# A change to a kernel

A Trainium2 kernel in Tile. Each change is traced through the code before it is run; then its result is given, and at the end why.

## The inputs

From the reference program:

~~~python
kernel_name = 'mk_gnn_preln_d1_gnn_r8_06bf6d'
_drawn_inputs = setup_inputs
def setup_inputs(seed: int=0):
    np.random.seed(seed)
    _w = jnp.asarray
    def _rec_inputs():
        import jax
        import jax.numpy as jnp
        _gk = jax.random.key(seed)
        x = -0.0003713 + 1 * jax.random.normal(jax.random.fold_in(_gk, 1), (12500, 256), jnp.float32)
        _s = jax.random.randint(jax.random.fold_in(_gk, 2), (100000,), 0, 12500, jnp.int32)
        _d = jax.random.randint(jax.random.fold_in(_gk, 3), (100000,), 0, 12500, jnp.int32)
        _loop = jnp.arange(12500, dtype=jnp.int32)
        src = jnp.concatenate([_s, _d, _loop])
        dst = jnp.concatenate([_d, _s, _loop])
        _o = jnp.argsort(dst, stable=True)
        src = src[_o]
        dst = dst[_o]
        edge_type_8 = jax.random.randint(jax.random.fold_in(_gk, 12), (212500,), 0, 8, jnp.int32)
        return (x, src, dst, edge_type_8)
    x, src, dst, edge_type_8 = _rec_inputs()
    def _L0_gnn_setup():
        import jax, jax.numpy as jnp
        import numpy as np
        N_NODES = 6250
        N_EDGES = 100000
        IN_FEAT = 256
        OUT_FEAT = 256
        NUM_RELS = 8
        ALPHA = 0.5
        key = jax.random.key(seed)
        k1, k2, k3, k4, k5, k6 = jax.random.split(key, 6)
        x = jax.random.normal(k1, (N_NODES, IN_FEAT), dtype=jnp.float32)
        edge_index = jax.random.randint(k2, (2, N_EDGES), 0, N_NODES, dtype=jnp.int64)
        edge_type = jax.random.randint(k3, (N_EDGES,), 0, NUM_RELS, dtype=jnp.int64)
        gain = float(np.sqrt(2.0))
        lim_w = gain * float(np.sqrt(6.0 / (IN_FEAT + OUT_FEAT)))
        weight = jax.random.uniform(k4, (NUM_RELS, IN_FEAT, OUT_FEAT), dtype=jnp.float32, minval=-lim_w, maxval=lim_w)
        loop_weight = jax.random.uniform(k5, (IN_FEAT, OUT_FEAT), dtype=jnp.float32, minval=-lim_w, maxval=lim_w)
        h_bias = jnp.zeros((OUT_FEAT,), dtype=jnp.float32)
        return {'edge_index': edge_index, 'x': x, 'edge_type': edge_type, 'weight': weight, 'h_bias': h_bias, 'loop_weight': loop_weight}
    _L0_gnn_all = _L0_gnn_setup()
    _L0_gnn_in = {k: v for k, v in _L0_gnn_all.items() if k in ('weight', 'h_bias', 'loop_weight')}
    del _L0_gnn_all
    return {'x': x, 'src': src, 'dst': dst, 'edge_type_8': edge_type_8, 'L0_gnn_weight': _L0_gnn_in['weight'], 'L0_gnn_h_bias': _L0_gnn_in['h_bias'], 'L0_gnn_loop_weight': _L0_gnn_in['loop_weight']}
def setup_inputs(seed=0):
    import zlib
    import numpy as np
    out = dict(_drawn_inputs(seed))
    spreads = {'L0_gnn_h_bias': (0.0, 0.31)}
    factors = {}
    for name, (base, spread) in spreads.items():
        noise = np.random.default_rng([zlib.crc32(name.encode()), seed]).standard_normal(out[name].shape)
        drawn = base * np.exp(spread * noise) if base else spread * noise
        out[name] = jnp.asarray(drawn.astype(out[name].dtype))
    for name, factor in factors.items():
        out[name] = (out[name] * factor).astype(out[name].dtype)
    return out
~~~

## The kernel

This version passes the check below.

~~~python
import dataclasses
from contextlib import ExitStack
import concourse.bass as bass
import concourse.tile as tile
from concourse import mybir
from concourse.masks import make_identity, make_lower_triangular
from concourse._compat import with_exitstack
F32 = mybir.dt.float32
BF16 = mybir.dt.bfloat16
I32 = mybir.dt.int32
AF = mybir.ActivationFunctionType
ALU = mybir.AluOpType
AX = mybir.AxisListType
PSUM = bass.MemoryType.PSUM
DRAM = bass.MemoryType.DRAM
SYNC_DEP = mybir.DependencyInfo(mybir.DependencyClass.Sync, mybir.DependencyReason.DATA)
DVE = mybir.EngineType.DVE
P = 128
EPS = 1e-5
ALPHA = 0.5
XG = 4
WIN = 16
GROUP = 128
SLOTS = 6
CLEARED = 3
RING = GROUP * SLOTS
MSGS = 41
AHEAD = 38
QUAD = 4
PAIR = 2
BATCH = 4
ROWS = 6
FIRST = 4
SPLIT = 5
LATE = 8
PREP = 30
REGS = 16
class Plan:
    def __init__(self, N, E):
        self.NT = NT = -(-E // P)
        slack = 6.5 * (E / 4) ** 0.5 / P + 1.0
        self.rate = rate = E / (N * P)
        self.low = [(1 / rate, -slack / rate), (1.1 / rate, -(2.0 + 0.1 * E / P) / rate)]
        self.high = [(1 / rate, slack / rate)]
        self.starts = list(range(0, N, GROUP))
        self.ends = self.starts[1:] + [N]
        self.NG = NG = len(self.starts)
        self.last = [
            min([NT - 1, *(int((e + 2 - b) / a) + 1 for a, b in self.low)]) for e in self.ends]
        self.last = [min(NT - 1, t + (PAIR - 1 - t) % PAIR) for t in self.last]
        self.last[-1] = NT - 1
        a, b = self.high[0]
        self.first = [max(0, int((s - WIN - 2 - b) / a) - 1) if s else 0 for s in self.starts]
def general_path(tc, x, src, dst, etype, bias, out, h32, w, wl, ident):
    nc = tc.nc
    N, D = x.shape
    E = src.shape[0]
    KC = D // P
    R = w.shape[2] // D
    with tc.tile_pool(name="gd", bufs=1, space=DRAM) as gd, \
            tc.tile_pool(name="gc", bufs=1) as gc, \
            tc.tile_pool(name="gs", bufs=1) as gs, \
            tc.tile_pool(name="gp", bufs=1, space=PSUM) as gp:
        hx = gd.tile([N * R, D], F32, name="hx")
        acc = gd.tile([N + P, D], F32, name="gacc")
        before = gc.tile([P, P], F32, name="before")
        make_lower_triangular(nc, before, val=1.0, diag=False)
        spare = gc.tile([P, 1], F32, name="spare")
        nc.gpsimd.iota(spare, pattern=[[0, 1]], base=N, channel_multiplier=1,
                       allow_small_or_imprecise_dtypes=True)
        bias_bc = gc.tile([P, D], F32, name="bias_bc")
        nc.sync.dma_start(
            bias_bc, bass.AP(tensor=bias.tensor, offset=bias.offset, ap=[[0, P], [1, D]]))
        def at(a, start, n):
            return a[start : start + n] if isinstance(start, int) else a[bass.ds(start, n)]
        def nodes(d0, n):
            hr = gs.tile([P, D], F32, name="g_hr")
            nc.sync.dma_start(hr[:n], at(h32, d0, n))
            xr = gs.tile([P, D], F32, name="g_xr")
            nc.sync.dma_start(xr[:n], at(x, d0, n))
            pt = gp.tile([P, KC, P], F32, name="g_pt")
            for c in range(KC):
                nc.tensor.transpose(pt[:, c, :n], hr[:n, c * P : (c + 1) * P], ident[:n, :n])
            ht = gs.tile([P, KC, P], F32, name="g_ht")
            nc.vector.tensor_copy(ht[:, :, :n], pt[:, :, :n])
            ph = gp.tile([P, D], F32, name="g_ph")
            for c in range(KC):
                nc.tensor.matmul(ph[:n], ht[:, c, :n], wl[:, c, :], start=(c == 0), stop=(c == KC - 1))
            nc.vector.tensor_add(xr[:n], xr[:n], ph[:n])
            nc.vector.tensor_add(xr[:n], xr[:n], bias_bc[:n])
            nc.sync.dma_start(at(acc, d0, n), xr[:n])
            hs = gs.tile([P, R, D], F32, name="g_hs")
            for r in range(R):
                pr = gp.tile([P, D], F32, name="g_pr")
                for c in range(KC):
                    nc.tensor.matmul(
                        pr[:n], ht[:, c, :n], w[:, c, r * D : (r + 1) * D],
                        start=(c == 0), stop=(c == KC - 1))
                nc.vector.tensor_copy(hs[:n, r, :], pr[:n])
            nc.sync.dma_start(
                at(hx.rearrange("(n r) d -> n r d", r=R), d0, n), hs[:n])
        def edges(e0, n):
            column = [[1, n], [1, 1]]
            c = {}
            for name, a in (("s", src), ("d", dst), ("t", etype)):
                i = gs.tile([P, 1], I32, name=f"g_{name}")
                nc.sync.dma_start(i[:n], at(a, e0, n).rearrange("(p q) -> p q", q=1))
                c[name] = gs.tile([P, 1], F32, name=f"g_{name}f")
                nc.vector.tensor_copy(c[name][:n], i[:n])
            row = gs.tile([P, P], I32, name="g_row")
            nc.sync.dma_start(row[:n, :n], at(dst, e0, n).unsqueeze(0).to_broadcast([n, n]))
            same = gs.tile([P, P], F32, name="g_same")
            nc.vector.tensor_copy(same[:n, :n], row[:n, :n])
            nc.vector.tensor_scalar(same[:n, :n], same[:n, :n], c["d"][:n], None, op0=ALU.is_equal)
            earlier = gs.tile([P, P], F32, name="g_earlier")
            nc.vector.tensor_mul(earlier[:n, :n], same[:n, :n], before[:n, :n])
            moved = gs.tile([P, 1], F32, name="g_moved")
            nc.vector.tensor_reduce(moved[:n], earlier[:n, :n], AX.X, ALU.max)
            away = gs.tile([P, 1], F32, name="g_away")
            nc.vector.tensor_sub(away[:n], spare[:n], c["d"][:n])
            nc.vector.tensor_mul(away[:n], away[:n], moved[:n])
            to = gs.tile([P, 1], I32, name="g_to")
            nc.vector.tensor_add(to[:n], away[:n], c["d"][:n])
            of = gs.tile([P, 1], I32, name="g_of")
            nc.vector.scalar_tensor_tensor(
                of[:n], c["s"][:n], float(R), c["t"][:n], op0=ALU.mult, op1=ALU.add)
            m = gs.tile([P, D], F32, name="g_m")
            nc.gpsimd.indirect_dma_start(
                out=m[:n], out_offset=None, in_=hx[:, :],
                in_offset=bass.IndirectOffsetOnAxis(ap=of[:n, 0:1], axis=0))
            ps = gp.tile([P, D], F32, name="g_ps")
            nc.tensor.matmul(ps[:n], same[:n, :n], m[:n], start=True, stop=True)
            ss = gs.tile([P, D], F32, name="g_ss")
            nc.vector.tensor_copy(ss[:n], ps[:n])
            nc.gpsimd.indirect_dma_start(
                out=acc[:, :], out_offset=bass.IndirectOffsetOnAxis(ap=to[:n, 0:1], axis=0),
                in_=ss[:n], in_offset=None, compute_op=ALU.add)
        for body, total in ((nodes, N), (edges, E)):
            if total // P:
                with tc.For_i(0, total // P * P, P) as i:
                    body(i, P)
            if total % P:
                body(total // P * P, total % P)
        nc.sync.dma_start(out, acc[:N])
@with_exitstack
def kernel_body(
    ctx: ExitStack,
    tc: tile.TileContext,
    x: bass.AP,
    src: bass.AP,
    dst: bass.AP,
    etype: bass.AP,
    weight: bass.AP,
    bias: bass.AP,
    loop_weight: bass.AP,
    out: bass.AP,
):
    nc = tc.nc
    N, D = x.shape
    E = src.shape[0]
    R = weight.shape[0]
    KC = D // P
    C = R * WIN
    assert C <= P and KC * C <= 512
    plan = Plan(N, E)
    NJ = N // P
    NM = NJ * P
    NR = N - NM
    NT = plan.NT
    NTF = E // P
    EL = E - (NT - 1) * P
    NB = -(-NT // P)
    scale = ALPHA**0.5
    loop_scale = (1.0 - ALPHA) ** 0.5
    dram = ctx.enter_context(tc.tile_pool(name="dram", bufs=1, space=DRAM))
    h32 = dram.tile([N, D], F32, name="h32")
    htab = dram.tile([N, 3 * D], BF16, name="htab")
    const = ctx.enter_context(tc.tile_pool(name="const", bufs=1))
    ident = const.tile([P, P], F32, name="ident")
    iota_i = const.tile([P, C], I32, name="iota_i")
    iota_f = const.tile([P, C], F32, name="iota_f")
    eps = const.tile([P, 1], F32, name="eps")
    ones = const.tile([P, 1], F32, name="ones")
    zero = const.tile([P, 1], F32, name="zero")
    bias_bc = const.tile([P, D], F32, name="bias_bc")
    w = const.tile([P, KC, R * D], F32, name="w")
    wl = const.tile([P, KC, D], F32, name="wl")
    gidx = const.tile([P, NB * P], I32, name="gidx")
    col = const.tile([P, NB * P], F32, name="col")
    low = const.tile([P, NB], F32, name="low")
    high = const.tile([P, NB], F32, name="high")
    counts = const.tile([P, NB], F32, name="counts")
    flag = const.tile([1, 1], I32, name="flag")
    NK = -(-N // RING)
    wraps = const.tile([P, NK], F32, name="wraps")
    def edges(t):
        return P if t < NTF else EL
    with ExitStack() as main:
        ring = main.enter_context(tc.tile_pool(name="ringp", bufs=1))
        acc = ring.tile([P, KC, R, RING + 2 * WIN], F32, name="acc")
        ep = main.enter_context(tc.tile_pool(name="ep", bufs=2))
        rowp = main.enter_context(tc.tile_pool(name="rowp", bufs=ROWS))
        splitp = main.enter_context(tc.tile_pool(name="splitp", bufs=2))
        small = main.enter_context(tc.tile_pool(name="small", bufs=4))
        msgs = main.enter_context(tc.tile_pool(name="msgs", bufs=MSGS))
        ohs = main.enter_context(tc.tile_pool(name="ohs", bufs=3))
        dense = main.enter_context(tc.tile_pool(name="dense", bufs=2))
        rows = main.enter_context(tc.tile_pool(name="rows", bufs=3))
        ps_e = main.enter_context(tc.tile_pool(name="ps_e", bufs=5, space=PSUM))
        ps_d = main.enter_context(tc.tile_pool(name="ps_d", bufs=1, space=PSUM))
        ps_o = main.enter_context(tc.tile_pool(name="ps_o", bufs=2, space=PSUM))
        msg, oh, offsets, kind = {}, {}, {}, {}
        added, zeroed = {}, {}
        state = {"h32": None, "htab": None}
        def load_indices(b):
            nat = {}
            for name, a, pad in (("s", src, 0), ("d", dst, -1), ("t", etype, 0)):
                n = ep.tile([P, P], I32, name=f"nat_{name}")
                full = min(P, NTF - b * P)
                if full < P:
                    nc.vector.memset(n, pad)
                e0 = b * P * P
                if full:
                    nc.sync.dma_start(
                        n[:full, :], a[e0 : e0 + full * P].rearrange("(p q) -> p q", q=P))
                if full < P and NTF < NT:
                    nc.sync.dma_start(
                        n[full : full + 1, :EL], a[NTF * P : E].rearrange("(p q) -> p q", p=1))
                nat[name] = n
            return nat
        def put(b, cols, dtype_f, to):
            pt = ps_d.tile([P, D], F32, tag="pt", name="ptr")
            nc.tensor.transpose(pt[:, :P], cols, ident)
            nc.vector.tensor_copy(to[:, b * P : (b + 1) * P], pt[:, :P])
        def sources(b, nat):
            sf = ep.tile([P, P], F32, name="sf")
            nc.vector.tensor_copy(sf, nat["s"])
            put(b, sf, I32, gidx)
        def columns(b, nat):
            base = small.tile([P, 1], F32, name="base")
            nc.vector.tensor_scalar(
                base, nat["d"][:, 0:1], low[:, b : b + 1], high[:, b : b + 1], op0=ALU.max, op1=ALU.min)
            rel = ep.tile([P, P], F32, name="rel")
            nc.vector.tensor_scalar(rel, nat["d"], base, None, op0=ALU.subtract)
            ok = ep.tile([P, P], F32, name="ok")
            nc.vector.tensor_scalar(ok, rel, 0.0, None, op0=ALU.is_ge)
            nc.vector.scalar_tensor_tensor(ok, rel, float(WIN), ok, op0=ALU.is_lt, op1=ALU.mult)
            nc.vector.scalar_tensor_tensor(rel, nat["t"], float(WIN), rel, op0=ALU.mult, op1=ALU.add)
            nc.vector.scalar_tensor_tensor(rel, rel, 1.0, ok, op0=ALU.add, op1=ALU.mult)
            nc.vector.tensor_reduce(counts[:, b : b + 1], ok, AX.X, ALU.add)
            put(b, rel, F32, col)
            return base
        def places(b, base):
            wrapped = small.tile([P, NK], F32, name="wrapped")
            nc.vector.tensor_scalar(wrapped, wraps, base, None, op0=ALU.is_lt)
            turns = small.tile([P, 1], F32, name="turns")
            nc.vector.tensor_reduce(turns, wrapped, AX.X, ALU.add)
            pos = small.tile([P, 1], F32, name="pos")
            nc.vector.scalar_tensor_tensor(pos, turns, float(-RING), base, op0=ALU.mult, op1=ALU.add)
            pt = ps_d.tile([P, D], F32, tag="pt", name="ptr")
            nc.tensor.transpose(pt[0:1, :P], pos, ident)
            offs = small.tile([1, P], I32, name="offs")
            nc.vector.tensor_copy(offs, pt[0:1, :P])
            return offs
        def verdict():
            count = small.tile([P, 1], F32, name="count")
            nc.vector.tensor_reduce(count, counts, AX.X, ALU.add)
            pc = ps_d.tile([P, D], F32, tag="pt", name="ptr")
            nc.tensor.matmul(pc[0:1, 0:1], count, ones, start=True, stop=True)
            nc.vector.tensor_scalar(flag, pc[0:1, 0:1], float(E), None, op0=ALU.not_equal)
            state["general"] = nc.values_load(flag[0:1, 0:1], min_val=0, max_val=1)
        place = {}
        def prepare(b):
            got = {}
            return [
                lambda: got.update(load_indices(b)),
                lambda: sources(b, got),
                lambda: got.update(base=columns(b, got)),
                lambda: place.update({b: places(b, got["base"])}),
            ] + [verdict] * (b == NB - 1)
        x_main = x[:NM].rearrange("(p j) d -> p j d", p=P)
        h_main = h32[:NM].rearrange("(p j) d -> p j d", p=P)
        t_main = htab[:NM].rearrange("(p j) d -> p j d", p=P)
        groups = [(j, min(XG, NJ - j), P) for j in range(0, NJ, XG)]
        if NR:
            groups.insert(1, (NJ, 1, NR))
        def moments(rows_, n, k, name):
            stats = small.tile([P, BATCH, 6], F32, name=f"{name}stats")
            mv = small.tile([P, BATCH, 2], F32, name=f"{name}mv")
            for j in range(k):
                nc.vector.bn_stats(stats[:n, j, :], rows_[j])
            for j in range(k):
                nc.vector.bn_aggr(mv[:n, j, :], stats[:n, j, :])
            rstd = small.tile([P, BATCH], F32, name=f"{name}rstd")
            nc.scalar.activation(rstd[:n, :k], mv[:n, :k, 1], AF.Sqrt, bias=eps[:n], scale=1.0)
            shift = small.tile([P, BATCH], F32, name=f"{name}shift")
            def after():
                nc.vector.reciprocal(rstd[:n, :k], rstd[:n, :k])
                nc.vector.scalar_tensor_tensor(
                    shift[:n, :k], mv[:n, :k, 0], -1.0, rstd[:n, :k], op0=ALU.mult, op1=ALU.mult)
                for j in range(k):
                    nc.scalar.activation(
                        rows_[j], rows_[j], AF.Relu, bias=shift[:n, j : j + 1], scale=rstd[:n, j : j + 1])
            return after
        xts = {}
        def load_rows(i):
            if i < len(groups):
                j0, nj, n = groups[i]
                xts[i] = rowp.tile([P, XG, D], F32, name="xt")
                if n == P:
                    nc.sync.dma_start(xts[i][:, :nj, :], x_main[:, j0 : j0 + nj, :])
                else:
                    nc.sync.dma_start(xts[i][:n, 0, :], x[NM:])
        def norm_rows(i):
            j0, nj, n = groups[i]
            xt = xts.pop(i)
            after = moments([xt[:n, j, :] for j in range(nj)], n, nj, "n_")
            def rest():
                after()
                if n == P:
                    nc.sync.dma_start(h_main[:, j0 : j0 + nj, :], xt[:, :nj, :])
                else:
                    nc.sync.dma_start(h32[NM:], xt[:n, 0, :])
                load_rows(i + ROWS - 2)
            return rest
        def load_split(i):
            if i < len(groups):
                j0, nj, n = groups[i]
                xts[i] = rowp.tile([P, XG, D], F32, name="xt")
                if n == P:
                    nc.sync.dma_start(xts[i][:, :nj, :], h_main[:, j0 : j0 + nj, :])
                else:
                    nc.sync.dma_start(xts[i][:n, 0, :], h32[NM:])
        def split_rows(i):
            j0, nj, n = groups[i]
            got = {}
            def parts(k):
                return got["ht"][:n, :nj, k * D : (k + 1) * D]
            def first():
                load_split(i + 2)
                got["xt"] = xts.pop(i)
                got["h"] = got["xt"][:n, :nj, :]
                got["ht"] = splitp.tile([P, XG, 3 * D], BF16, name="ht")
                nc.scalar.activation(parts(0), got["h"], AF.Copy)
            def second():
                nc.vector.tensor_sub(got["h"], got["h"], parts(0))
                nc.scalar.activation(parts(1), got["h"], AF.Copy)
            def third():
                nc.vector.tensor_sub(parts(2), got["h"], parts(1))
            def fourth():
                if n == P:
                    nc.sync.dma_start(t_main[:, j0 : j0 + nj, :], got["ht"][:, :nj, :])
                else:
                    nc.sync.dma_start(htab[NM:], got["ht"][:n, 0, :])
            return [first, second, third, fourth]
        def gather(t):
            n = edges(t)
            if t % QUAD:
                kind[t] = kind[t - 1]
            elif state["htab"] is not None and t >= state["htab"] + LATE:
                kind[t] = "split"
            elif state["h32"] is not None and t >= state["h32"] + LATE:
                kind[t] = "h"
            else:
                kind[t] = "x"
            table = {"split": htab, "h": h32, "x": x}[kind[t]]
            if kind[t] == "split":
                msg[t] = msgs.tile([P, 3 * D], BF16, tag="msg", name="msg")
            else:
                msg[t] = msgs.tile([P, D], F32, tag="msg", name="msg")
            nc.gpsimd.indirect_dma_start(
                out=msg[t][:n], out_offset=None, in_=table[:, :],
                in_offset=bass.IndirectOffsetOnAxis(ap=gidx[:n, t : t + 1], axis=0))
        def onehots(t):
            n = min(QUAD, NT - t)
            which = BF16 if kind[t] == "split" else F32
            o = ohs.tile([P, QUAD, C], which, tag="oh", name="oh")
            nc.vector.tensor_tensor(
                o[:, :n, :], iota_f.unsqueeze(1).to_broadcast([P, n, C]),
                col[:, t : t + n].unsqueeze(2).to_broadcast([P, n, C]), op=ALU.is_equal)
            for i in range(n):
                oh[t + i] = o[:, i, :]
        def load_offsets(t0):
            n = min(REGS, NT - t0)
            b, q = divmod(t0, P)
            _, vals = nc.values_load_multi_w_load_instructions(
                place[b][0:1, q : q + n], engines=[DVE], min_val=0, max_val=RING - 1,
                skip_runtime_bounds_check_because="clamped to the ring where it is computed")
            for i, v in enumerate(vals):
                offsets[t0 + i] = v
        def edge_sums(t):
            n = edges(t)
            m, o = msg.pop(t), oh.pop(t)
            K = 3 if kind[t] == "split" else 1
            if t % PAIR == 0:
                sums["ps"] = ps_e.tile([P, PAIR, KC, R, WIN], F32, name="ps")
            ps = sums["ps"][:, t % PAIR]
            for c in range(KC):
                for k in range(K):
                    nc.tensor.matmul(
                        ps[:, c].rearrange("p r d -> p (r d)"),
                        m[:n, k * D + c * P : k * D + (c + 1) * P], o[:n],
                        start=(k == 0), stop=(k == K - 1))
            return ps
        sums = {}
        order = RING + WIN
        def add_sums(t, ps):
            a = acc[:, :, :, bass.ds(offsets.pop(t), WIN)]
            a = dataclasses.replace(a, dep_tracking_offset=order)
            i = nc.vector.tensor_tensor(a, a, ps, op=ALU.add)
            added[t] = i.ins
            for g in range(1, plan.NG):
                if plan.first[g] == t:
                    assert not plan.first[g] or (g, "slot") in zeroed
                    for k in [k for k in zeroed if k[0] == g or k[1] == "wrap"]:
                        tc.add_manual_dep(
                            i.ins, zeroed.pop(k).name, SYNC_DEP, reason="columns are empty")
        def clear(g):
            s0 = plan.starts[g] % RING
            a = acc[:, :, :, s0 : s0 + GROUP].rearrange("p c r d -> p (c r) d")
            i = nc.scalar.activation(a, zero.unsqueeze(2).to_broadcast([P, KC * R, GROUP]), AF.Copy)
            zeroed[g, "slot"] = i.ins
        got = {}
        def group_ahead(g):
            d0, n = plan.starts[g], plan.ends[g] - plan.starts[g]
            def begin():
                got["h", g] = rows.tile([P, D], F32, name="hr")
                nc.sync.dma_start(got["h", g][:n], h32[d0 : d0 + n])
                got["x", g] = rows.tile([P, D], F32, name="xr")
                nc.sync.dma_start(got["x", g][:n], x[d0 : d0 + n])
            def own():
                pst = ps_d.tile([P, KC, P], F32, tag="pt", name="pst")
                for c in range(KC):
                    nc.tensor.transpose(
                        pst[:, c, :n], got["h", g][:n, c * P : (c + 1) * P], ident[:n, :n])
                got["self", g] = dense.tile([P, KC, GROUP], F32, name="self_t")
                nc.scalar.activation(got["self", g][:, :, :n], pst[:, :, :n], AF.Copy)
                xr = got["x", g]
                nc.vector.tensor_add(xr[:n], xr[:n], bias_bc[:n])
            return [(0.0, begin), (0.4, own)]
        def group_work(g):
            d0, n = plan.starts[g], plan.ends[g] - plan.starts[g]
            s0 = d0 % RING
            first_dep = [True]
            def wrap():
                i = nc.vector.tensor_add(
                    acc[:, :, :, 0:WIN], acc[:, :, :, 0:WIN], acc[:, :, :, RING : RING + WIN])
                tc.add_manual_dep(i.ins, added[plan.last[g]].name, SYNC_DEP, reason="sums complete")
                i = nc.vector.memset(acc[:, :, :, RING : RING + WIN], 0.0)
                zeroed[g, "wrap"] = i.ins
            def product(r, c):
                if (r, c) == (R, 0):
                    got["out", g] = ps_o.tile([P, D], F32, name="po")
                if r == R:
                    lhs, rhs = got["self", g][:, c, :n], wl[:, c, :]
                else:
                    lhs, rhs = acc[:, c, r, s0 : s0 + n], w[:, c, r * D : (r + 1) * D]
                i = nc.tensor.matmul(got["out", g][:n], lhs, rhs, start=(r == R and c == 0),
                                     stop=(r == R - 1 and c == KC - 1))
                if r < R and first_dep[0]:
                    first_dep[0] = False
                    tc.add_manual_dep(i.ins, added[plan.last[g]].name, SYNC_DEP, reason="sums complete")
            def finish():
                xr = got.pop(("x", g))
                nc.vector.tensor_add(xr[:n], xr[:n], got["out", g][:n])
                nc.sync.dma_start(out[d0 : d0 + n], xr[:n])
                if g + SLOTS < plan.NG:
                    clear(g + SLOTS)
            work = [(0.0, wrap)] if s0 == 0 and g else []
            for r in [R, *range(R)]:
                for c in range(KC):
                    work.append((0.55, lambda r=r, c=c: product(r, c)))
            work.append((0.0, finish))
            return work
        with tc.manual_schedule():
            load = prepare(0)
            load[0]()
            for i in range(ROWS - 2):
                load_rows(i)
            make_identity(nc, ident)
            nc.gpsimd.iota(iota_i, pattern=[[1, C]], base=1, channel_multiplier=0)
            tid = small.tile([P, NB], I32, name="tid")
            nc.gpsimd.iota(tid, pattern=[[P, NB]], base=0, channel_multiplier=1)
            for k in range(NK):
                nc.gpsimd.memset(wraps[:, k : k + 1], (k + 1) * RING - 0.5)
            nc.vector.memset(eps, EPS)
            nc.vector.memset(ones, 1.0)
            nc.vector.memset(zero, 0.0)
            load[1]()
            for t in range(min(AHEAD, NT)):
                gather(t)
            for bound, lines in ((low, plan.low), (high, plan.high)):
                whole = small.tile([P, NB], I32, name="whole")
                f = small.tile([P, NB], F32, name="bound_f")
                nc.vector.tensor_scalar(f, tid, *lines[0], op0=ALU.mult, op1=ALU.add)
                for a, b in lines[1:]:
                    other = small.tile([P, NB], F32, name="bound_o")
                    nc.vector.tensor_scalar(other, tid, a, b, op0=ALU.mult, op1=ALU.add)
                    nc.vector.tensor_max(f, f, other)
                nc.vector.tensor_scalar(
                    whole, f, 0.0, float(max(0, N - WIN)), op0=ALU.max, op1=ALU.min)
                nc.vector.tensor_copy(bound, whole)
            load[2]()
            nc.vector.tensor_copy(iota_f, iota_i)
            for f in load[3:]:
                f()
            nc.vector.memset(acc[:, :, :, RING:].rearrange("p c r d -> p (c r) d"), 0.0)
            for g in range(min(CLEARED, plan.NG)):
                clear(g)
            background = [(4 * (g - CLEARED), lambda g=g: clear(g))
                          for g in range(CLEARED, min(SLOTS, plan.NG))]
            done = {"norm": 0, "weights": False}
            def load_weights():
                nc.sync.dma_start(
                    bias_bc, bass.AP(tensor=bias.tensor, offset=bias.offset, ap=[[0, P], [1, D]]))
                for c in range(KC):
                    nc.sync.dma_start(
                        w[:, c, :].rearrange("p (r o) -> p r o", r=R),
                        weight[:, c * P : (c + 1) * P, :].rearrange("r p o -> p r o"))
                    nc.sync.dma_start(wl[:, c, :], loop_weight[c * P : (c + 1) * P, :])
            def scale_weights():
                for c in range(KC):
                    nc.scalar.mul(w[:, c, :], w[:, c, :], scale)
                    nc.scalar.mul(wl[:, c, :], wl[:, c, :], loop_scale)
                done["weights"] = True
            def norms_end(t):
                state["h32"] = t + AHEAD
                load_weights()
                load_split(0)
                load_split(1)
                background.append((t + 6, scale_weights))
                at = t + AHEAD + 1
                for i in range(len(groups)):
                    for k, f in enumerate(split_rows(i)):
                        background.append((at + 2 * k, f))
                    at += SPLIT
                background.append((at + 4, lambda: state.update(htab=at + 4 + AHEAD)))
                background.sort(key=lambda a: a[0])
            def blocks_ahead(t):
                if (t + AHEAD + PREP) % P == 0 and t + AHEAD + PREP < NT:
                    for k, f in enumerate(prepare((t + AHEAD + PREP) // P)):
                        background.append((t + 5 * k, f))
                    background.sort(key=lambda a: a[0])
            def batch(t):
                ts = [t + i for i in range(BATCH) if kind.get(t + i) == "x"]
                runs = [[i for i in ts if edges(i) == P], [i for i in ts if edges(i) < P]]
                return [moments([msg[i][: edges(i), :] for i in run], edges(run[0]), len(run), "e_")
                        for run in runs if run]
            queue = []
            waiting = []
            next_group = 0
            load_offsets(0)
            after = []
            for i in range(min(FIRST, len(groups) - 1)):
                after.append(norm_rows(i))
                if len(after) > 1:
                    after.pop(0)()
            done["norm"] = min(FIRST, len(groups) - 1)
            for t in range(0, 2 * BATCH, BATCH):
                after += batch(t)
                while len(after) > 1:
                    after.pop(0)()
            onehots(0)
            for t in range(NT):
                if t + AHEAD < NT:
                    gather(t + AHEAD)
                blocks_ahead(t)
                for f in after:
                    f()
                after = []
                if t % BATCH == BATCH - 1:
                    after = batch(t + 1 + BATCH)
                elif done["norm"] < len(groups):
                    for i in range(1 if NT > 400 else 20):
                        if done["norm"] < len(groups):
                            after.append(norm_rows(done["norm"]))
                            done["norm"] += 1
                    if NT <= 400:
                        for f in after:
                            f()
                        after = []
                    if done["norm"] == len(groups):
                        for f in after:
                            f()
                        after = []
                        norms_end(t)
                if t % QUAD == 1 and t + QUAD - 1 < NT:
                    onehots(t + QUAD - 1)
                if t % REGS == 0 and t + REGS < NT:
                    load_offsets(t + REGS)
                ps = edge_sums(t)
                while background and background[0][0] <= t:
                    background.pop(0)[1]()
                budget = total = 0.0
                for until, c, _ in queue:
                    total += c
                    budget = max(budget, total / max(1, until - t) + 1e-9)
                while queue and (budget > 0 or t >= queue[0][0]):
                    _, c, f = queue.pop(0)
                    budget -= c
                    f()
                waiting.append((t, ps))
                if len(waiting) == PAIR or t == NT - 1:
                    for one in waiting:
                        add_sums(*one)
                    waiting = []
                while (next_group < plan.NG and plan.last[next_group] <= t
                       and (done["weights"] or (NT <= 400 and done["norm"] == len(groups)))):
                    g = next_group
                    while background and NT <= 400:
                        background.pop(0)[1]()
                    until = plan.first[g + SLOTS] - 1 if g + SLOTS < plan.NG else NT - 1
                    work = [] if g else group_ahead(0)
                    work += group_work(g)
                    if g + 1 < plan.NG:
                        work[-8:-8] = group_ahead(g + 1)
                    for c, f in work:
                        queue.append((min(until, t + int(GROUP * plan.rate)), c, f))
                    next_group += 1
            while background:
                background.pop(0)[1]()
            while queue:
                queue.pop(0)[2]()
    with tc.If(state["general"]):
        general_path(tc, x, src, dst, etype, bias, out, h32, w, wl, ident)
_INS = ['x', 'src', 'dst', 'edge_type_8', 'L0_gnn_weight', 'L0_gnn_h_bias', 'L0_gnn_loop_weight']
def kernel(**inputs):
    import numpy as _np
    import concourse.bacc as _bacc
    import concourse.tile as _tile
    from concourse import mybir as _mybir
    from concourse.bass_utils import run_bass_kernel_spmd as _run
    nc = _bacc.Bacc("TRN2", target_bir_lowering=False, num_devices=1)
    arrays, args = {}, []
    for name in _INS:
        a = _np.ascontiguousarray(inputs[name])
        arrays[f"in_{name}_dram"] = a
        args.append(nc.dram_tensor(f"in_{name}_dram", a.shape, _mybir.dt.from_np(a.dtype), kind="ExternalInput").ap())
    shape = tuple(inputs["x"].shape)
    args.append(nc.dram_tensor("out_0_dram", shape, _mybir.dt.float32, kind="ExternalOutput").ap())
    with _tile.TileContext(nc) as tc:
        kernel_body(tc, *args)
    r = _run(nc, [arrays], core_ids=[0])
    return r.results[0]["out_0_dram"]
~~~

## The check

Each version is built for the chip and then run in the instruction-level simulator with its race detector on. The run must end, and the outputs must be finite and agree with the reference within bounds. A version can fail by a data race, a semaphore race, a deadlock, NaN or inf, wrong values, a read of memory that it has not written, or a refusal by the build. The simulator fills memory that was never written with NaN and refuses most reads of bytes that still belong to an earlier tile. Tile gives a tile its slot at its first write; tiles of one tag take their slots in the order in which the code first writes them, while other ready work may be reordered; a deadlock over slots is found when the kernel is built. The race detector takes semaphore waits and drains, with what follows from them, as order. Queue order serves between TensorE's matmuls and transposes, except in the row-tile case below; on another engine it does not order a compute instruction's write after an earlier compute instruction's read, whatever the distance. It also counts as data races, when nothing orders them, two engines on one PSUM bank and 32-partition quadrant, reads included; two matmuls from different row tiles of one tiling mode into one bank and quadrant; and two Pool instructions in which different Q7 cores both read or both write the same 16 partitions, the cores being counted from each operand's start partition. A wait on an engine's compute instruction covers its earlier compute instructions. Most reads of SBUF or PSUM bytes last written under another tensor's name are refused, padding included.

## Change 1, to the kernel above

~~~diff
--- before.py
+++ after.py
@@ -19,12 +19,12 @@
 EPS = 1e-5
 ALPHA = 0.5
 XG = 4
-WIN = 16
+WIN = 22
 GROUP = 128
 SLOTS = 6
 CLEARED = 3
 RING = GROUP * SLOTS
-MSGS = 41
+MSGS = 40
 AHEAD = 38
 QUAD = 4
 PAIR = 2
@@ -37,18 +37,19 @@
 REGS = 16
 class Plan:
     def __init__(self, N, E):
-        self.NT = NT = -(-E // P)
-        slack = 6.5 * (E / 4) ** 0.5 / P + 1.0
-        self.rate = rate = E / (N * P)
-        self.low = [(1 / rate, -slack / rate), (1.1 / rate, -(2.0 + 0.1 * E / P) / rate)]
+        self.NT = -(-E // P)
+        self.NU = NU = -(-self.NT // PAIR)
+        U = PAIR * P
+        slack = 6.5 * (E / 4) ** 0.5 / U + 1.0
+        self.rate = rate = E / (N * U)
+        self.low = [(1 / rate, -slack / rate), (1.1 / rate, -(1.5 + 0.1 * E / U) / rate)]
         self.high = [(1 / rate, slack / rate)]
         self.starts = list(range(0, N, GROUP))
         self.ends = self.starts[1:] + [N]
-        self.NG = NG = len(self.starts)
+        self.NG = len(self.starts)
         self.last = [
-            min([NT - 1, *(int((e + 2 - b) / a) + 1 for a, b in self.low)]) for e in self.ends]
-        self.last = [min(NT - 1, t + (PAIR - 1 - t) % PAIR) for t in self.last]
-        self.last[-1] = NT - 1
+            min([NU - 1, *(int((e + 2 - b) / a) + 1 for a, b in self.low)]) for e in self.ends]
+        self.last[-1] = NU - 1
         a, b = self.high[0]
         self.first = [max(0, int((s - WIN - 2 - b) / a) - 1) if s else 0 for s in self.starts]
 def general_path(tc, x, src, dst, etype, bias, out, h32, w, wl, ident):
@@ -161,7 +162,7 @@
     R = weight.shape[0]
     KC = D // P
     C = R * WIN
-    assert C <= P and KC * C <= 512
+    assert KC * C <= 512
     plan = Plan(N, E)
     NJ = N // P
     NM = NJ * P
@@ -169,7 +170,11 @@
     NT = plan.NT
     NTF = E // P
     EL = E - (NT - 1) * P
-    NB = -(-NT // P)
+    U = PAIR * P
+    NU = plan.NU
+    NUF = E // U
+    EU = E - NUF * U
+    NB = -(-NU // P)
     scale = ALPHA**0.5
     loop_scale = (1.0 - ALPHA) ** 0.5
     dram = ctx.enter_context(tc.tile_pool(name="dram", bufs=1, space=DRAM))
@@ -185,8 +190,8 @@
     bias_bc = const.tile([P, D], F32, name="bias_bc")
     w = const.tile([P, KC, R * D], F32, name="w")
     wl = const.tile([P, KC, D], F32, name="wl")
-    gidx = const.tile([P, NB * P], I32, name="gidx")
-    col = const.tile([P, NB * P], F32, name="col")
+    gidx = const.tile([P, NB * PAIR * P], I32, name="gidx")
+    col = const.tile([P, NB, PAIR, P], F32, name="col")
     low = const.tile([P, NB], F32, name="low")
     high = const.tile([P, NB], F32, name="high")
     counts = const.tile([P, NB], F32, name="counts")
@@ -195,14 +200,17 @@
     wraps = const.tile([P, NK], F32, name="wraps")
     def edges(t):
         return P if t < NTF else EL
+    def place_of(t):
+        u, i = divmod(t, PAIR)
+        return u // P, i, u % P
     with ExitStack() as main:
         ring = main.enter_context(tc.tile_pool(name="ringp", bufs=1))
         acc = ring.tile([P, KC, R, RING + 2 * WIN], F32, name="acc")
-        ep = main.enter_context(tc.tile_pool(name="ep", bufs=2))
+        ep = main.enter_context(tc.tile_pool(name="ep", bufs=1))
         rowp = main.enter_context(tc.tile_pool(name="rowp", bufs=ROWS))
         splitp = main.enter_context(tc.tile_pool(name="splitp", bufs=2))
         small = main.enter_context(tc.tile_pool(name="small", bufs=4))
-        msgs = main.enter_context(tc.tile_pool(name="msgs", bufs=MSGS))
+        msgs = main.enter_context(tc.tile_pool(name="msgs", bufs=MSGS // PAIR))
         ohs = main.enter_context(tc.tile_pool(name="ohs", bufs=3))
         dense = main.enter_context(tc.tile_pool(name="dense", bufs=2))
         rows = main.enter_context(tc.tile_pool(name="rows", bufs=3))
@@ -215,40 +223,41 @@
         def load_indices(b):
             nat = {}
             for name, a, pad in (("s", src, 0), ("d", dst, -1), ("t", etype, 0)):
-                n = ep.tile([P, P], I32, name=f"nat_{name}")
-                full = min(P, NTF - b * P)
+                n = ep.tile([P, U], I32, name=f"nat_{name}")
+                full = min(P, NUF - b * P)
                 if full < P:
                     nc.vector.memset(n, pad)
-                e0 = b * P * P
+                e0 = b * P * U
                 if full:
                     nc.sync.dma_start(
-                        n[:full, :], a[e0 : e0 + full * P].rearrange("(p q) -> p q", q=P))
-                if full < P and NTF < NT:
+                        n[:full, :], a[e0 : e0 + full * U].rearrange("(p q) -> p q", q=U))
+                if full < P and EU:
                     nc.sync.dma_start(
-                        n[full : full + 1, :EL], a[NTF * P : E].rearrange("(p q) -> p q", p=1))
+                        n[full : full + 1, :EU], a[NUF * U : E].rearrange("(p q) -> p q", p=1))
                 nat[name] = n
             return nat
-        def put(b, cols, dtype_f, to):
+        def put(cols, to):
             pt = ps_d.tile([P, D], F32, tag="pt", name="ptr")
-            nc.tensor.transpose(pt[:, :P], cols, ident)
-            nc.vector.tensor_copy(to[:, b * P : (b + 1) * P], pt[:, :P])
+            for i in range(PAIR):
+                nc.tensor.transpose(pt[:, i * P : (i + 1) * P], cols[:, i * P : (i + 1) * P], ident)
+            nc.vector.tensor_copy(to, pt[:, : PAIR * P])
         def sources(b, nat):
-            sf = ep.tile([P, P], F32, name="sf")
+            sf = ep.tile([P, U], F32, name="sf")
             nc.vector.tensor_copy(sf, nat["s"])
-            put(b, sf, I32, gidx)
+            put(sf, gidx[:, b * PAIR * P : (b + 1) * PAIR * P])
         def columns(b, nat):
             base = small.tile([P, 1], F32, name="base")
             nc.vector.tensor_scalar(
                 base, nat["d"][:, 0:1], low[:, b : b + 1], high[:, b : b + 1], op0=ALU.max, op1=ALU.min)
-            rel = ep.tile([P, P], F32, name="rel")
+            rel = ep.tile([P, U], F32, name="rel")
             nc.vector.tensor_scalar(rel, nat["d"], base, None, op0=ALU.subtract)
-            ok = ep.tile([P, P], F32, name="ok")
+            ok = ep.tile([P, U], F32, name="ok")
             nc.vector.tensor_scalar(ok, rel, 0.0, None, op0=ALU.is_ge)
             nc.vector.scalar_tensor_tensor(ok, rel, float(WIN), ok, op0=ALU.is_lt, op1=ALU.mult)
             nc.vector.scalar_tensor_tensor(rel, nat["t"], float(WIN), rel, op0=ALU.mult, op1=ALU.add)
             nc.vector.scalar_tensor_tensor(rel, rel, 1.0, ok, op0=ALU.add, op1=ALU.mult)
             nc.vector.tensor_reduce(counts[:, b : b + 1], ok, AX.X, ALU.add)
-            put(b, rel, F32, col)
+            put(rel, col[:, b, :, :].rearrange("p i u -> p (i u)"))
             return base
         def places(b, base):
             wrapped = small.tile([P, NK], F32, name="wrapped")
@@ -364,53 +373,68 @@
             else:
                 kind[t] = "x"
             table = {"split": htab, "h": h32, "x": x}[kind[t]]
-            if kind[t] == "split":
-                msg[t] = msgs.tile([P, 3 * D], BF16, tag="msg", name="msg")
-            else:
-                msg[t] = msgs.tile([P, D], F32, tag="msg", name="msg")
+            if t % PAIR == 0:
+                if kind[t] == "split":
+                    both = msgs.tile([P, PAIR, 3 * D], BF16, tag="msg", name="msg")
+                else:
+                    both = msgs.tile([P, PAIR, D], F32, tag="msg", name="msg")
+                for i in range(PAIR):
+                    msg[t + i] = both[:, i, :]
+            b, i, u = place_of(t)
+            at = (b * PAIR + i) * P + u
             nc.gpsimd.indirect_dma_start(
                 out=msg[t][:n], out_offset=None, in_=table[:, :],
-                in_offset=bass.IndirectOffsetOnAxis(ap=gidx[:n, t : t + 1], axis=0))
+                in_offset=bass.IndirectOffsetOnAxis(ap=gidx[:n, at : at + 1], axis=0))
         def onehots(t):
             n = min(QUAD, NT - t)
             which = BF16 if kind[t] == "split" else F32
-            o = ohs.tile([P, QUAD, C], which, tag="oh", name="oh")
-            nc.vector.tensor_tensor(
-                o[:, :n, :], iota_f.unsqueeze(1).to_broadcast([P, n, C]),
-                col[:, t : t + n].unsqueeze(2).to_broadcast([P, n, C]), op=ALU.is_equal)
+            o = ohs.tile([P, QUAD // PAIR, PAIR, C], which, tag="oh", name="oh")
+            b, _, u = place_of(t)
+            k = 0
+            for v, i in ((n // PAIR, PAIR), (1, n % PAIR)):
+                if v and i:
+                    cols = col[:, b, :i, u + k : u + k + v].rearrange("p i u -> p u i")
+                    nc.vector.tensor_tensor(
+                        o[:, k : k + v, :i, :],
+                        iota_f.unsqueeze(1).unsqueeze(1).to_broadcast([P, v, i, C]),
+                        cols.unsqueeze(3).to_broadcast([P, v, i, C]), op=ALU.is_equal)
+                    k += v
             for i in range(n):
-                oh[t + i] = o[:, i, :]
-        def load_offsets(t0):
-            n = min(REGS, NT - t0)
-            b, q = divmod(t0, P)
+                oh[t + i] = o[:, i // PAIR, i % PAIR, :]
+        def load_offsets(u0):
+            n = min(REGS, NU - u0)
+            b, q = divmod(u0, P)
             _, vals = nc.values_load_multi_w_load_instructions(
                 place[b][0:1, q : q + n], engines=[DVE], min_val=0, max_val=RING - 1,
                 skip_runtime_bounds_check_because="clamped to the ring where it is computed")
             for i, v in enumerate(vals):
-                offsets[t0 + i] = v
+                offsets[u0 + i] = v
         def edge_sums(t):
             n = edges(t)
             m, o = msg.pop(t), oh.pop(t)
             K = 3 if kind[t] == "split" else 1
             if t % PAIR == 0:
-                sums["ps"] = ps_e.tile([P, PAIR, KC, R, WIN], F32, name="ps")
-            ps = sums["ps"][:, t % PAIR]
+                bank = ps_e.tile([P, 512], F32, name="ps")
+                sums["ps"] = bank[:, : KC * C].rearrange("p (c r d) -> p c r d", c=KC, r=R)
+            ps = sums["ps"]
+            end = t == NT - 1 or t % PAIR == PAIR - 1
             for c in range(KC):
                 for k in range(K):
                     nc.tensor.matmul(
                         ps[:, c].rearrange("p r d -> p (r d)"),
                         m[:n, k * D + c * P : k * D + (c + 1) * P], o[:n],
-                        start=(k == 0), stop=(k == K - 1))
+                        start=(t % PAIR == 0 and c == 0 and k == 0),
+                        stop=(end and c == KC - 1 and k == K - 1))
             return ps
         sums = {}
         order = RING + WIN
-        def add_sums(t, ps):
-            a = acc[:, :, :, bass.ds(offsets.pop(t), WIN)]
+        def add_sums(u, ps):
+            a = acc[:, :, :, bass.ds(offsets.pop(u), WIN)]
             a = dataclasses.replace(a, dep_tracking_offset=order)
             i = nc.vector.tensor_tensor(a, a, ps, op=ALU.add)
-            added[t] = i.ins
+            added[u] = i.ins
             for g in range(1, plan.NG):
-                if plan.first[g] == t:
+                if plan.first[g] == u:
                     assert not plan.first[g] or (g, "slot") in zeroed
                     for k in [k for k in zeroed if k[0] == g or k[1] == "wrap"]:
                         tc.add_manual_dep(
@@ -537,8 +561,8 @@
                 background.append((at + 4, lambda: state.update(htab=at + 4 + AHEAD)))
                 background.sort(key=lambda a: a[0])
             def blocks_ahead(t):
-                if (t + AHEAD + PREP) % P == 0 and t + AHEAD + PREP < NT:
-                    for k, f in enumerate(prepare((t + AHEAD + PREP) // P)):
+                if (t + AHEAD + PREP) % U == 0 and t + AHEAD + PREP < NT:
+                    for k, f in enumerate(prepare((t + AHEAD + PREP) // U)):
                         background.append((t + 5 * k, f))
                     background.sort(key=lambda a: a[0])
             def batch(t):
@@ -547,7 +571,6 @@
                 return [moments([msg[i][: edges(i), :] for i in run], edges(run[0]), len(run), "e_")
                         for run in runs if run]
             queue = []
-            waiting = []
             next_group = 0
             load_offsets(0)
             after = []
@@ -586,8 +609,8 @@
                         norms_end(t)
                 if t % QUAD == 1 and t + QUAD - 1 < NT:
                     onehots(t + QUAD - 1)
-                if t % REGS == 0 and t + REGS < NT:
-                    load_offsets(t + REGS)
+                if t % (PAIR * REGS) == 0 and t // PAIR + REGS < NU:
+                    load_offsets(t // PAIR + REGS)
                 ps = edge_sums(t)
                 while background and background[0][0] <= t:
                     background.pop(0)[1]()
@@ -599,23 +622,22 @@
                     _, c, f = queue.pop(0)
                     budget -= c
                     f()
-                waiting.append((t, ps))
-                if len(waiting) == PAIR or t == NT - 1:
-                    for one in waiting:
-                        add_sums(*one)
-                    waiting = []
-                while (next_group < plan.NG and plan.last[next_group] <= t
+                u = t // PAIR
+                whole = t % PAIR == PAIR - 1 or t == NT - 1
+                if whole:
+                    add_sums(u, ps)
+                while (whole and next_group < plan.NG and plan.last[next_group] <= u
                        and (done["weights"] or (NT <= 400 and done["norm"] == len(groups)))):
                     g = next_group
                     while background and NT <= 400:
                         background.pop(0)[1]()
-                    until = plan.first[g + SLOTS] - 1 if g + SLOTS < plan.NG else NT - 1
+                    until = PAIR * plan.first[g + SLOTS] - 1 if g + SLOTS < plan.NG else NT - 1
                     work = [] if g else group_ahead(0)
                     work += group_work(g)
                     if g + 1 < plan.NG:
                         work[-8:-8] = group_ahead(g + 1)
                     for c, f in work:
-                        queue.append((min(until, t + int(GROUP * plan.rate)), c, f))
+                        queue.append((min(until, t + int(GROUP * plan.rate * PAIR)), c, f))
                     next_group += 1
             while background:
                 background.pop(0)[1]()
~~~

### Trace

1. Hunks in order.
   - Constants: `WIN` 22, `MSGS` 40. `Plan` now counts units of 256 edges.
   - The assert keeps only `KC * C <= 512`. `U`, `NU`, `NUF`, `EU` and `NB` are added or redefined.
   - `gidx` is `[P, NB*PAIR*P]` and `col` is `[P, NB, PAIR, P]`. `acc` widens with `WIN`.
   - `ep` gets bufs 1 with tiles `[P, U]`. `msgs` gets `MSGS // PAIR` slots of paired tiles.
   - `put` does two transposes. `gather`, `onehots` and `load_offsets` are re-indexed.
   - `edge_sums` accumulates a pair into one bank tile. `add_sums` runs per unit.
   - `blocks_ahead` and the main loop follow units.

2. Sizes. N=12500, E=212500, D=256, R=8, KC=2. NT=1661, NTF=1660, EL=20. U=256, NU=831, NUF=830, EU=20, NB=7. C=176 and KC*C=352, so the remaining assert holds.

3. Plan. Slack is 6.5*230.5/256+1=6.85 units and rate is 0.0664, so one unit covers about 15.06 nodes and slack is about 103 nodes. `first[2]`=7, `first[3]`=16, `first[6]`=41, `last[0]`=16. Are the clears early enough? Groups 0 to 2 are cleared up front. Groups 3 to 5 are cleared at t=0, 4 and 8, while unit 16 is added at t=33. Group 6 is cleared by `finish` of group 0, with deadline 2*41-1=81. Norms end near t=29 and weights are scaled six tiles later. This leaves room.

4. Windows. 22 nodes hold about 374 edges against 256 in a unit, which is generous. A miss sets `flag` and the general path replaces the output. The largest offset is 767 and 767+22=789, inside the 812 columns of `acc`.

5. `load_indices(6)`: full=830-768=62. Row 62 receives `a[212480:212500]`, and the memset fills the rest with pad. The -1 destinations give `rel` below 0, so `ok` is 0. All bytes read are written.

6. `put`: `pt` is `[P,256]` fp32, 1 KiB in one bank. The two transposes go to columns 0:128 and 128:256 and nothing accumulates between them. `gidx` column (b*2+i)*128+u equals `at = (b * PAIR + i) * P + u`. For t=1660, u=830, b=6 and column 12*128+62, the row filled in step 5. The indices agree.

7. `onehots`: is the operand legal? `cols` has free steps (1 over u, 128 over i, 0 over C), three free dims. The output is three dims at most. The Trainium skill's scalar-operand page names three 3-D patterns for this layout, and its SBUF page carries the partition count separately, so three free dims fit. For t=1660, n=1: the first pair of the loop has v=0 and is skipped, the second gives v=1, i=1. u is even at each quad start, so u+1 stays in the block.

8. `msgs` slots: at even t, `gather(t+38)` opens pair t/2+19. Pairs t/2 to t/2+18 are unread, 19 of them, and pair t/2-1 was consumed by `edge_sums` of t-1. Twenty slots suffice and the waited matmuls precede it in code. `kind` changes only at multiples of 4, so both halves of a pair agree. No cycle arises here.

9. PSUM group: `start` is set only for even t, c=0, k=0. Does c=1 of the even tile add onto an old sum? The skill's PSUM page says the first flag clears the bits of the whole 2 KiB bank in the written quadrants, so c=1 finds clear bits and overwrites. The odd tile then adds. The tile is `[P, 512]`, one whole bank, so no neighbour is cleared. t=1660 stands alone and `end` is true. The values come out right.

10. Offsets: `load_offsets(0)`, then at t=0 units 16 to 31, at t=32 units 32 to 47. At t=224 unit 128 is loaded. `prepare(1)` starts at t=188 and its `places` runs at 203, before 224; `sources` runs at 193, before the gather of tile 256 at t=218. The last load takes 15 units. The offsets' register pressure stays at 32 or fewer.

11. `ep` with bufs 1: do the three `nat_` tiles share one slot? Under a tag shared by variable name, the base version's last block (full=124) would memset the third tile on VectorE ahead of the copy that frees the first, a deadlock over its two slots. That version passes, so the tags follow the names, and there are six: `nat_s`, `nat_d`, `nat_t`, `sf`, `rel`, `ok`. Blocks are 256 tiles apart, so one slot each is enough for order.

12. SBUF total, bytes per partition, padded to 32.
   - const: ident 512, iotas 1408, eps/ones/zero 96, bias 1024, w 16384, wl 2048, gidx 7168, col 7168, low/high/counts 96, flag 32, wraps (NK=17) 96. Sum 36032.
   - acc: 16*812*4=51968. Running 88000.
   - ep: 6*1024=6144. 94144.
   - rowp: 6*4096=24576. 118720.
   - splitp: 2*6144=12288. 131008.
   - small: base, turns, pos, count 128; wrapped 96; offs 512; two moment sets 384; tid, whole, bound_f, bound_o 128. 1248*4=4992. 136000.
   - msgs: 20*3072=61440. 197440.
   - ohs: 4*176*4=2816, times 3 is 8448. 205888.
   - dense: 2*1024=2048. 207936.
   - rows: 3*2048=6144. 214080.

13. The limit: the skill's SBUF page gives 224 KiB less 16 KiB of descriptor scratch, about 208 KiB, 212992 bytes. The total is 1088 above it. Without any padding, `small` falls by 880 and const by 152, giving 213048, still 56 above.

14. Cross-check with the base. acc was 768 less, ohs 2304 less, gidx and col 1024 less, iotas 384 less; msgs was 1536 more, and the NB-sized tiles 608 more. That gives 211744, inside 212992 by 1248, consistent with its passing. The change adds 2336 net: halving `ep` bufs only cancels its doubled width, and `MSGS` 40 and 41 both give 20 slots.

15. Weighing. Logic, indices, slots and PSUM flags close. The space sum does not: `rows`, opened last among the SBUF pools inside `main`, finds too little left, which is met at build time before any instruction runs. The residual doubt is the exact usable limit, given only as approximate. The forecast is a refusal for lack of SBUF space.

Verdict before the run: the build refuses it (chance of passing: 30 in 100).

### Result

The version was refused by the build.

~~~text
ValueError: Not enough space for pool "rows" with 6 kb per partition, max_allocated=0 in MemoryType.SB. There was 4.78125 kb per partition left
  Pool allocated at kernel.py:216
  line 664, in kernel: kernel_body(tc, *args)
~~~

## Trying a fix

Steps 12, 13 and 15 found it: pool "rows" wants 6 kb and has 4.78125 kb left, 1248 bytes per partition short. `ohs` grew with `WIN`, yet only two quads overlap; one slot fewer returns 2816 bytes and keeps windows, pairs and lookahead.

~~~diff
--- before.py
+++ after.py
@@ -212,5 +212,5 @@
         small = main.enter_context(tc.tile_pool(name="small", bufs=4))
         msgs = main.enter_context(tc.tile_pool(name="msgs", bufs=MSGS // PAIR))
-        ohs = main.enter_context(tc.tile_pool(name="ohs", bufs=3))
+        ohs = main.enter_context(tc.tile_pool(name="ohs", bufs=2))
         dense = main.enter_context(tc.tile_pool(name="dense", bufs=2))
         rows = main.enter_context(tc.tile_pool(name="rows", bufs=3))
~~~

The pool `rows` then fits with 1568 bytes to spare, and no SBUF pool opens after it in that scope. Two slots hold: `onehots` of the next quad is written at t % QUAD == 1, after every `edge_sums` of the quad before the current one, so no slot cycle arises. The remaining risk is a fault in the pair accumulation, the one-hot patterns or the unit bounds that the refusal hid; steps 6 to 10 hold on recount. Chance of passing: 82 in 100.

The patched version passed the check.

The run confirms the shortfall in `rows`: with one `oh` slot fewer the version builds and passes, though it was not run on a chip. The patch cures the fault by saving real bytes, and it keeps the windows and pairs. It gives up one quad of lead for the one-hots. Lowering `AHEAD` to 36 and `MSGS` to 38 would free 3072 bytes instead, untested.

## Why change 1 failed

Every slot of every tag in the SBUF pools open together must fit in the partition. The size in the message covers two tags, `hr` and `xr`, with three slots each. `rows` is named because it is the pool that finds too little left; it is the last SBUF pool opened inside `main`, and `gc` and `gs` open after `main` has closed. The passing kernel was protected by about 1088 spare bytes, as the message implies, against a net growth of 2336. The SBUF page of the Trainium skill gives about 208 KiB usable.

On a chip. The build refuses this version, so no program exists and nothing reaches a chip.

The trace in hindsight. Steps 12 to 14 decided it, and the cause is the real one. Step 13 is false in "The total is 1088 above it": the message makes it 1248. Step 12's 207936 before `rows` recounts from the printed tiles; against 212992 the message implies 208096, and no printed line shows the missing 160. It may lie in the limit, which the message does not print, or in a tile that is not shown. Step 14's "inside 212992 by 1248" shifts by the same amount, to 1088; its net of 2336 recounts. Step 13's "still 56 above" shifts by the same amount, to 216. Step 11 inferred the default tag from the passing kernel, not from a line. The refused build could not test the logic of steps 3 to 10; the patched version leaves that logic as it was and passes.

To carry over. When a change widens a constant that sizes several tiles, add up every SBUF pool per tag, slot and padded byte up to the last pool opened, and compare it with the room the passing kernel had left. Halving `bufs` saves nothing where the tile width doubles.
